# A change to a kernel

A Trainium2 kernel in raw Bass. Each change is traced through the code before it is run; then its result is given, and at the end why.

## The inputs

From the reference program:

~~~python
kernel_name = 'mk_gps_d2_gnn_r64_6ef481'
~~~

The reference program's inputs, by name, type and shape:

~~~text
x: float32 [128, 512]
src: int32 [2048]
dst: int32 [2048]
edge_weight: float32 [2048]
L0_gnn_W_gcn: float32 [2, 512, 512]
L0_gnn_b_gcn: float32 [2, 512]
L0_gnn_W_mlp: float32 [2, 512, 512]
L0_gnn_b_mlp: float32 [2, 512]
L0_mix_Wq: float32 [512, 512]
L0_mix_Wkv: float32 [1024, 512]
L0_ffn_Wg: float32 [512, 8]
L0_ffn_W1: float32 [8, 512, 1024]
L0_ffn_b1: float32 [8, 1024]
L0_ffn_W2: float32 [8, 1024, 512]
L0_ffn_b2: float32 [8, 512]
L1_gnn_W: float32 [512, 512]
L1_gnn_b: float32 [512]
L1_gnn_diffusion_weights: float32 [4]
L1_mix_W_qkv: float32 [512, 1536]
L1_mix_W_out: float32 [512, 512]
L1_mix_b_out: float32 [512]
L1_ffn_gate_w: float32 [512, 16]
L1_ffn_routing_bias: float32 [16]
L1_ffn_w1: float32 [16, 512, 1365]
L1_ffn_w2: float32 [16, 512, 1365]
L1_ffn_w3: float32 [16, 1365, 512]
L1_ffn_sw1: float32 [512, 1365]
L1_ffn_sw2: float32 [512, 1365]
L1_ffn_sw3: float32 [1365, 512]
~~~

## The kernel

This version passes the check below. Parts that the changes do not touch are left out, as marked.

~~~python
import numpy as np
import concourse.bass as bass
from concourse import mybir
ALU = mybir.AluOpType
ACT = mybir.ActivationFunctionType
AX_X = mybir.AxisListType.X
F32 = mybir.dt.float32
F32R = mybir.dt.float32r
I32 = mybir.dt.int32
P = 128
D = 512
KT = D // P
EDGES = 2048
ET = EDGES // P
EQ = 4
HEADS = 8
DH = D // HEADS
PAIRS = HEADS // 2
PW = 2 * (DH + 1)
E0 = 8
F0 = 1024
TOP0 = max(P * 2 // E0, 1)
EG = P // TOP0
GROUPS = E0 // EG
# ... lines 25 to 28 left out
NE = E1 + 1
CHUNK = [(0, 512), (512, 512), (1024, F1 - 1024)]
NC = len(CHUNK)
FT = -(-F1 // P)
JOIN = 3
JOINED = NE // JOIN * JOIN - (NE % JOIN == 0) * JOIN
assert NE - JOINED == 2
ALONE = JOIN
CARRY = [F1 * j // P * P for j in range(1, JOIN)]
CARRY = [0] + [F1 * j - c for j, c in zip(range(1, JOIN), CARRY)] + [0]
TILES = [(F1 + CARRY[j]) // P for j in range(JOIN - 1)] + [-(-(F1 + CARRY[JOIN - 1]) // P), FT]
LAST_ROWS = [P] * (JOIN - 1) + [F1 + CARRY[JOIN - 1] - (TILES[JOIN - 1] - 1) * P, F1 - (FT - 1) * P]
H_COLS = max(FT * P, F1 + max(CARRY))
DOWN = [[(0, 3), (3, 3), (6, 3), (9, n - 9)] for n in TILES]
HT_CHUNK = [[(0, 4), (4, 4), (8, n - 8)] for n in TILES]
W3_UNITS = len(DOWN[0])
UNITS = 2 * KT + W3_UNITS
SLOTS = 5
SMALL = (3 * ET, 2 * KT, 4, KT * E0, KT * E1, E1)
SETS = 2 * GROUPS * CHUNKS0
PAIRS_N = 6
SLOT = 3 * D
LN_EPS = 1e-5
ATT_EPS = 1e-6
LEAK = 0.01
TINY = 1e-37
HALF = [slice(0, D // 2), slice(D // 2, D)]
HALF_T = [slice(0, KT // 2), slice(KT // 2, KT)]
def even(n):
    return n + n % 2
def up32(n):
    return -(-n // 32) * 32
def gps_kernel(nc, x, small_in, gcn_w, mlp_w, mlp_b, wq0, wk0, wv0, w1_0, b1_0, w2_0, b2_0,
               gnn_w, gnn_b, wq1, wk1, wv1, wout, bout, w1, w2, sw1, sw2, w3, out):
    base = up32(nc.sbuf_base)
    size_set = KT * EG * D * 4
    at_d = base + SLOTS * size_set + 32
    size_w = KT * D * 4
    size_pair = 2 * SLOT * 4
    def slot_at(i):
        return base + size_set * i
    def place(name, shape, dt, at):
        return nc.alloc_sbuf_tensor_at(name, shape, dt, offset=at)
    class Cursor:
        def __init__(self, at):
            self.at = at
        def __call__(self, name, shape, dt=F32):
            t = place(name, shape, dt, self.at)
            self.at += up32(int(np.prod(shape[1:])) * 4)
            return t
    w_set = [place(f"w_set{i}", [P, KT, EG, D], F32, slot_at(i)) for i in range(SLOTS)]
# ... lines 80 to 108 left out
    s_hi = [place(f"s_hi{i}", [P, SLOT], F32R, at) for i, at in enumerate(pair_at)]
    s_lo = [place(f"s_lo{i}", [P, SLOT], F32R, at + SLOT * 4) for i, at in enumerate(pair_at)]
# ... lines 111 to 115 left out
    x3 = x0
    xn = d("xn", [P, D])
# ... lines 118 to 136 left out
    def part(i):
        return small_sb[:, sum(SMALL[:i]):sum(SMALL[:i + 1])]
# ... lines 139 to 159 left out
    x1_total, minus_mean3, x3_squares = sums[:, 1:2], sums[:, 6:7], sums[:, 7:8]
# ... lines 161 to 171 left out
    hT_hi = d("hT_hi", [P, FT, P], F32R)
    hT_lo = d("hT_lo", [P, FT, P], F32R)
# ... lines 174 to 202 left out
    ps = nc.alloc_psum_tensor("ps", [P, 8, 512], F32)
    def bank(i):
        return ps[:, i, :]
    def tiles(i):
        return ps[:, i, :].rearrange("p (t n) -> p t n", t=KT)
    def row_of(i):
        return ps[:, i:i + NC, :].rearrange("p b n -> p (b n)")[:, 0:F1]
    def half_tiles(i, b):
        return ps[:, i + b, HALF[0]].rearrange("p (t n) -> p t n", t=KT // 2)
    def half_bank(i):
        return ps[:, i, HALF[0]]
    x2_ps = [half_bank(4), half_bank(7)]
    unit_1_ps = [half_bank(2), half_bank(3)]
    wout_halves = [ps[:, 2, 0:1 + D // 2], half_bank(6)]
    x_halves = [ps[:, i, HALF[0]].rearrange("p (t n) -> p t n", t=KT // 2) for i in (0, 6)]
    mix_halves = [ps[:, i, HALF[0]].rearrange("p (t n) -> p t n", t=KT // 2) for i in (0, 7)]
    mean2_ps = ps[:, 5, 0:2]
    GATE = slice(even(F1), even(F1) + E1)
    gate1_out = ps[:, 2, even(F1) - 2 * D:even(F1) - 2 * D + E1]
    def both_halves(i):
        return ps[:, i:i + 2, HALF[0]].rearrange("p b (t n) -> p b t n", t=KT // 2)
    def poly_bank(k):
        return bank(6 - k % 2)[:, 3 * P:4 * P]
    def sem(name):
        return nc.alloc_semaphore(name)
    ld_x, ld_small, ld_rows = sem("ld_x"), sem("ld_small"), sem("ld_rows")
    ld_k, ld_q, ld_v, ld_gnn_w, ld_wout = sem("ld_k"), sem("ld_q"), sem("ld_v"), sem("ld_gnn_w"), sem("ld_wout")
    ld_gcn = [sem(f"ld_gcn{i}") for i in range(2)]
    ld_mlp = [sem(f"ld_mlp{i}") for i in range(2)]
    ld_b, ld_l1_rows = sem("ld_b"), sem("ld_l1_rows")
    ld_set = [[sem(f"ld_set{i}_{t}") for t in range(KT)] for i in range(SLOTS)]
    ld_up = [[sem(f"ld_w{w}_{k}") for k in range(KT)] for w in (1, 2)]
    ld_down = [sem(f"ld_w3_{u}") for u in range(W3_UNITS)]
    consts = sem("consts")
    pool_seq = sem("pool_seq")
    seq = sem("seq")
    var_ready, rstd_ready = sem("var_ready"), sem("rstd_ready")
    deg_ready, dinv_ready = sem("deg_ready"), sem("dinv_ready")
    xn_ready, xnT_ps, xnT_ready = sem("xn_ready"), sem("xnT_ps"), sem("xnT_ready")
    hot_ready, hot_used = sem("hot_ready"), sem("hot_used")
    adj1_ready, adjT_ps, adjT_ready = sem("adj1_ready"), sem("adjT_ps"), sem("adjT_ready")
    y_ps, y_ready = sem("y_ps"), sem("y_ready")
    q_ps, k_ps, v_ps = sem("q_ps"), sem("k_ps"), sem("v_ps")
    negq_ready, negk_ready, expq_ready, expk_ready = (sem(n) for n in ("negq_ready", "negk_ready", "expq_ready", "expk_ready"))
    qphi_ready, kphi_ready, v_ready = sem("qphi_ready"), sem("kphi_ready"), sem("v_ready")
    scale_ps, xsT_ready = sem("scale_ps"), sem("xsT_ready")
    kv_ps, kv_ready, att_ps, mix_ready = sem("kv_ps"), sem("kv_ready"), sem("att_ps"), sem("mix_ready")
    ah_ps, ah_ready, gcn_ps, gcn_ready = sem("ah_ps"), sem("ah_ready"), sem("gcn_ps"), sem("gcn_ready")
    mlp_ps, leak_ready, gnn_ready = sem("mlp_ps"), sem("leak_ready"), sem("gnn_ready")
    gate0_ps, max0_ready, exp0_ready, probs_ready = sem("gate0_ps"), sem("max0_ready"), sem("exp0_ready"), sem("probs_ready")
    probs_bc, rank_seq = sem("probs_bc"), sem("rank_seq")
    poly_ps, poly_ready = sem("poly_ps"), sem("poly_ready")
    tok_ready, hot_gate_ready, gather_ps, exT_ready = sem("tok_ready"), sem("hot_gate_ready"), sem("gather_ps"), sem("exT_ready")
    gateT_ps, scatter_ready = sem("gateT_ps"), sem("scatter_ready")
    mid_ready, midT_ps, midT_ready = sem("mid_ready"), sem("midT_ps"), sem("midT_ready")
    ffn_used, unit_ps, unit_ready, ffn0_ps, x2_ready = (sem(n) for n in ("ffn_used", "unit_ps", "unit_ready", "ffn0_ps", "x2_ready"))
    mean2_ps_ready, poly_sums_ps, poly_sums_ready = sem("mean2_ps_ready"), sem("poly_sums_ps"), sem("poly_sums_ready")
    ld_gnn_b, scaled_poly_ready, zT_ps, zT_ready = sem("ld_gnn_b"), sem("scaled_poly_ready"), sem("zT_ps"), sem("zT_ready")
    x1_ready, x1_total_ready, squares_ready, gate_parts = (sem(n) for n in ("x1_ready", "x1_total_ready", "squares_ready", "gate_parts"))
    wout_sum_ready = sem("wout_sum_ready")
    gnn1_ps, mixT_ps, mixT_ready, wout_ps = sem("gnn1_ps"), sem("mixT_ps"), sem("mixT_ready"), sem("wout_ps")
    x_hi_ready, x_lo_ready = sem("x_hi_ready"), sem("x_lo_ready")
    negmax1_ready, exp1_ready, weights_ready = sem("negmax1_ready"), sem("exp1_ready"), sem("weights_ready")
    hi_ready, lo_ready, used, pads = sem("hi_ready"), sem("lo_ready"), sem("used"), sem("pads")
    act_ready, h_ready, carry_ready = sem("act_ready"), sem("h_ready"), sem("carry_ready")
    hT_ps, hT_hi_ready, hT_lo_ready = sem("hT_ps"), sem("hT_hi_ready"), sem("hT_lo_ready")
    out_ready, out_stored = sem("out_ready"), sem("out_stored")
    N_CONSTS = 7
    RANK_STEPS = 4
    def row(v):
        return v.rearrange("(a n) -> a n", a=1)
    def set_no(g, r, w):
        return 2 * CHUNKS0 * g + CHUNKS0 * w + r
    def loads_of(n):
        return 16 * (n // SLOTS + 1)
    def used_of(n, t):
        return KT * n + t + 1
    def kind_of(e):
        return e % JOIN if e < JOINED else ALONE
    def unit_w1(e, k):
        return k if isinstance(e, int) and e == 0 else UNITS * e - KT + k
    def unit_w2(e, k):
        if isinstance(e, int) and e == 0:
            return unit_w1(0, KT + k)
        if isinstance(e, int) and e == NE - 1:
            return unit_w1(e, KT + 1 + k)
        return UNITS * e - KT + 2 * KT + k
    def unit_w3(e, u):
        if isinstance(e, int) and e == NE - 2:
            return unit_w1(NE - 1, KT if u == 0 else 2 * KT + u)
        if isinstance(e, int) and e == NE - 1:
            return unit_w1(e, 3 * KT + u)
        return UNITS * e + UNITS + u
    def pair_of_w1(e, k):
        return (k if isinstance(e, int) and e == 0 else k - KT) % PAIRS_N
    def pair_of_w2(e, k):
        if isinstance(e, int) and e in (0, NE - 1):
            return pair_of_w1(e, unit_w2(e, k) - unit_w1(e, 0))
        return (k + KT) % PAIRS_N
    def pair_of_w3(e, u):
        if isinstance(e, int) and e >= NE - 2:
            return pair_of_w1(NE - 1, unit_w3(e, u) - unit_w1(NE - 1, 0))
        return u % PAIRS_N
    block = nc.Block()
    with block as blk:
        @blk.sync
        def _(sp):
            sp.dma_start(x0[:], x).then_inc(ld_x, 16)
            sp.dma_start(wk0_sb[:], wk0).then_inc(ld_k, 16)
            sp.dma_start(wq0_sb[:], wq0).then_inc(ld_q, 16)
            sp.dma_start(gcn0_sb[:], gcn_w[0]).then_inc(ld_gcn[0], 16)
            sp.dma_start(wv0_sb[:], wv0).then_inc(ld_v, 16)
            sp.dma_start(mlp0_sb[:], mlp_w[0]).then_inc(ld_mlp[0], 16)
            sp.dma_start(gcn1_sb[:], gcn_w[1]).then_inc(ld_gcn[1], 16)
            sp.dma_start(mlp1_sb[:], mlp_w[1]).then_inc(ld_mlp[1], 16)
            def load_set(g, r, w, t):
                slot = set_no(g, r, w) % SLOTS
                source = (w1_0, w2_0)[w]
                sp.dma_start(w_set[slot][:, t], source[g, r, :, t]).then_inc(ld_set[slot][t], 16)
            for r in range(CHUNKS0):
                for t in range(KT):
                    load_set(0, r, 0, t)
                if r == 0:
                    sp.wait_ge(hot_used, ET // EQ)
            for t in range(KT):
                load_set(0, 0, 1, t)
            sp.wait_ge(k_ps, 1)
            load_set(0, 1, 1, 0)
            sp.wait_ge(q_ps, 1)
            load_set(0, 1, 1, 1)
            sp.wait_ge(y_ps, 1)
            load_set(0, 1, 1, 2)
            sp.wait_ge(v_ps, 1)
            load_set(0, 1, 1, 3)
            sp.wait_ge(mlp_ps, 1)
            load_set(1, 0, 0, 0)
            sp.wait_ge(gcn_ps, 2)
# ... lines 340 to 343 left out
            for g, r, w in ((1, 1, 0), (1, 0, 1), (1, 1, 1)):
                for t in range(KT):
                    sp.wait_ge(ffn_used, used_of(set_no(g, r, w) - SLOTS, t))
                    load_set(g, r, w, t)
            for t, (to, w, landed) in enumerate(((wk1_sb, wk1, ld_k), (wq1_sb, wq1, ld_q), (wv1_sb, wv1, ld_v),
                                                 (gnn_w_sb, gnn_w, ld_gnn_w))):
                sp.wait_ge(ffn_used, used_of(set_no(0, 1, 1), t))
                sp.dma_start(to[:], w).then_inc(landed, 16)
            sp.wait_ge(ffn_used, used_of(set_no(1, 0, 0), 1))
            sp.dma_start(wout_sb[:, :, 2:2 + D], wout).then_inc(ld_wout, 16)
            def load_up(raw, landed, w, k):
                sp.dma_start(raw[k][:], w[P * k:P * k + P, :]).then_inc(landed[k], 16)
            def load_down(e, u, kind):
                t0, n = DOWN[kind][u]
                w = w3[bass.ds(e, 1)].rearrange("a p t n -> (a p) t n")
                sp.dma_start(w3_raw[u][:, 0:n], w[:, t0:t0 + n]).then_inc(ld_down[u], 16)
            def one(w, i):
                return w[bass.ds(i, 1)].rearrange("a r n -> (a r) n")
            def next_w1(e):
                for k in range(KT):
                    sp.wait_ge(lo_ready, unit_w1(e - 1, k) + 1)
                    load_up(w1_raw, ld_up[0], one(w1, e - 1), k)
            def next_w2(e):
                for k in range(KT):
                    sp.wait_ge(lo_ready, unit_w2(e - 1, k) + 1)
                    load_up(w2_raw, ld_up[1], one(w2, e - 1), k)
            def next_w3(e, kind):
                for u in range(W3_UNITS):
                    sp.wait_ge(lo_ready, unit_w3(e - 1, u) + 1)
                    load_down(e, u, kind)
            sp.wait_ge(unit_ps, 2)
            sp.dma_start(bout_all[:], row(bout).to_broadcast([P, D])).then_inc(ld_l1_rows, 16)
            for k in range(KT):
                load_up(w1_raw, ld_up[0], sw1, k)
            for k in range(KT):
                load_up(w2_raw, ld_up[1], sw2, k)
            for u in range(W3_UNITS):
                load_down(0, u, kind_of(0))
            next_w1(1)
            next_w2(1)
            next_w1(2)
            next_w3(1, kind_of(1))
            next_w2(2)
            with sp.Fori(JOIN, JOINED, JOIN) as e0:
                for j in range(JOIN):
                    e = e0 + j
                    next_w1(e)
                    next_w3(e - 1, (j - 1) % JOIN)
                    next_w2(e)
            for e in range(JOINED, NE - 1):
                next_w1(e)
                next_w3(e - 1, kind_of(e - 1))
                next_w2(e)
            next_w1(NE - 1)
            next_w3(NE - 2, kind_of(NE - 2))
            next_w2(NE - 1)
            next_w3(NE - 1, kind_of(NE - 1))
            sp.wait_ge(out_ready, 1)
            sp.dma_start(out, xn[:]).then_inc(out_stored, 16)
            sp.wait_ge(out_stored, 16)
        @blk.gpsimd
        def _(pool):
            pg = nc.gpsimd
            n = [0]
            def then(ins):
                n[0] += 1
                ins.then_inc(pool_seq, 1)
                pool.wait_ge(pool_seq, n[0])
            pg.iota(iota[:], [[1, P]], base=0, channel_multiplier=0, allow_small_or_imprecise_dtypes=True).then_inc(consts, 1)
            pg.memset(neg_half[:], -0.5).then_inc(consts, 1)
            then(pg.memset(ident[:], 0.0))
            pg.affine_select(out=ident[:], in_=ident[:], compare_op=ALU.not_equal, fill=1.0, base=0,
                             pattern=[[-1, P]], channel_multiplier=1).then_inc(consts, 1)
            pg.memset(ones[:], 1.0).then_inc(consts, 1)
            then(pg.memset(below[:], 1.0))
            pg.affine_select(out=below[:], in_=below[:], compare_op=ALU.is_gt, fill=0.0, base=0,
                             pattern=[[-1, P]], channel_multiplier=1).then_inc(consts, 1)
            then(pg.memset(below16[:], 1.0))
            pg.affine_select(out=below16[:], in_=below16[:], compare_op=ALU.is_gt, fill=0.0, base=0,
                             pattern=[[1, E1], [-1, E1]], channel_multiplier=0).then_inc(consts, 1)
            then(pg.memset(group_rows[:], 0.0))
            v = group_rows[:].rearrange("p g (j t) -> p (g j) t", j=EG)
            pg.affine_select(out=v, in_=v, compare_op=ALU.not_equal, fill=1.0, base=0,
                             pattern=[[-1, E0], [0, TOP0]], channel_multiplier=1).then_inc(consts, 1)
            def rsqrt_var(l):
                pool.wait_ge(var_ready, l + 1)
                pg.tensor_tensor(rstd[:], var_eps[:], neg_half[:], ALU.pow).then_inc(rstd_ready, 1)
            pool.wait_ge(consts, 2)
            rsqrt_var(0)
            pool.wait_ge(deg_ready, 1)
            pg.tensor_tensor(deg[:, 1:2], deg[:, 0:1], neg_half[:], ALU.pow).then_inc(dinv_ready, 1)
            rsqrt_var(1)
            rsqrt_var(2)
            def clear_pads(pairs):
                for i in pairs:
                    pg.memset(s_hi[i][:, F1:even(F1)].bitcast(F32), 0.0).then_inc(pads, 1)
                    pg.memset(s_lo[i][:, F1:even(F1)].bitcast(F32), 0.0).then_inc(pads, 1)
            pool.wait_ge(ffn0_ps, 2)
            clear_pads(range(4))
            pool.wait_ge(ld_small, 16)
            for k in range(KT):
                hi, lo = s_hi[pair_of_w1(0, k)][:, GATE], s_lo[pair_of_w1(0, k)][:, GATE]
                pg.tensor_copy(hi, gate1_w[:, k]).then_inc(gate_parts, 1)
                pool.wait_ge(gate_parts, 2 * k + 1)
                pg.tensor_tensor(lo, gate1_w[:, k], hi.bitcast(F32), ALU.subtract).then_inc(gate_parts, 1)
            pool.wait_ge(q_ps, 2)
            clear_pads(range(4, 5))
            pool.wait_ge(gnn1_ps, 1)
            clear_pads(range(5, PAIRS_N))
            rsqrt_var(3)
        @blk.scalar
        def _(act):
# ... lines 456 to 461 left out
            def copy_xnT(l, i):
                act.wait_ge(xnT_ps, l + 1)
                a.copy(xnT[:], tiles(i)).then_inc(xnT_ready, 1)
            def exp_q(l):
                act.wait_ge(negq_ready, l + 1)
                a.activation(neg_q[:], neg_q[:], ACT.Exp).then_inc(expq_ready, 1)
            def exp_k(l):
                act.wait_ge(negk_ready, l + 1)
                a.activation(neg_k[:], neg_k[:], ACT.Exp).then_inc(expk_ready, 1)
            def copy_v(l):
                act.wait_ge(v_ps, l + 1)
                v_in = bank(4).rearrange("p (h v) -> p h v", h=HEADS)
                if l == 0:
                    a.copy(v_aug[:, :, 0:DH], v_in).then_inc(v_ready, 1)
                else:
                    act.wait_ge(rstd_ready, 3)
                    a.activation(v_aug[:, :, 0:DH], v_in, ACT.Copy, scale=rstd[:]).then_inc(v_ready, 1)
            def copy_ah(i):
                act.wait_ge(ah_ps, i + 1)
                a.copy(ahT[:], tiles(1)).then_inc(ah_ready, 1)
            def leaked(layer):
                act.wait_ge(mlp_ps, layer + 1)
                a.mul(leak[:], bank(0), LEAK).then_inc(leak_ready, 1)
# ... lines 485 to 499 left out
            for g in range(GROUPS):
                for r in range(CHUNKS0):
                    act.wait_ge(ffn_used, used_of(set_no(g, r, 0), KT - 1))
                    if CHUNKS0 * g + r > 0:
                        act.wait_ge(midT_ps, CHUNKS0 * g + r)
                    a.activation(mid[:], bank(3 + CHUNKS0 * g + r), ACT.Gelu).then_inc(mid_ready, 1)
                if g == 0:
                    act.wait_ge(ffn_used, used_of(set_no(g, 1, 1), KT - 1))
                    a.activation(unit_out[:], bank(2), ACT.Copy, accum_out=unit_sum[:, 0:1]).then_inc(unit_ready, 1)
            for b in range(2):
                act.wait_ge(unit_ps, b + 1)
                a.activation(unit_out[:, HALF[b]], unit_1_ps[b], ACT.Copy,
                             accum_out=unit_sum[:, 1 + b:2 + b]).then_inc(unit_ready, 1)
# ... lines 513 to 516 left out
            for b in range(2):
                a.copy(x2[:, HALF[b]], x2_ps[b]).then_inc(x2_ready, 1)
            def hi_up(g, pair, raw, landed, e):
                act.wait_ge(landed, 16 * (e + 1))
                if not (isinstance(g, int) and g < PAIRS_N):
                    act.wait_ge(used, g - PAIRS_N + 1)
                a.copy(s_hi[pair][:, 0:F1], raw[:]).then_inc(hi_ready, 1)
            def hi_w1(e, k):
                hi_up(unit_w1(e, k), pair_of_w1(e, k), w1_raw[k], ld_up[0][k], e)
            def hi_w2(e, k):
                hi_up(unit_w2(e, k), pair_of_w2(e, k), w2_raw[k], ld_up[1][k], e)
            def hi_w3(e, u, kind):
                n = DOWN[kind][u][1]
                act.wait_ge(ld_down[u], 16 * (e + 1))
                act.wait_ge(used, unit_w3(e, u) - PAIRS_N + 1)
                a.copy(s_hi[pair_of_w3(e, u)][:, 0:n * D], w3_raw[u][:, 0:n].rearrange("p t n -> p (t n)")).then_inc(hi_ready, 1)
            def silu(e):
                act.wait_ge(used, unit_w1(e, KT - 1) + 1)
                if not (isinstance(e, int) and e == 0):
                    act.wait_ge(h_ready, e)
                else:
                    act.wait_ge(rstd_ready, 4)
                a.activation(act_a[:], row_of(0), ACT.Silu, scale=rstd[:]).then_inc(act_ready, 1)
            def hT_to_hi(e, c, kind):
                act.wait_ge(hT_ps, NC * e + c + 1)
                t0, n = HT_CHUNK[kind][c]
                a.copy(hT_hi[:, t0:t0 + n], tiles(NC + c)[:, 0:n]).then_inc(hT_hi_ready, 1)
            exp_k(1)
            copy_v(1)
# ... lines 546 to 548 left out
            for k in range(KT):
                if k > 1:
                    act.wait_ge(wout_sum_ready, k - 1)
                a.activation((xn, gnn)[k % 2][:], wout_sb[:, k, 2:2 + D], ACT.Copy, accum_out=wout_sum[:, k]).then_inc(wout_sum_ready, 1)
            hi_w1(0, 0)
            exp_q(1)
# ... lines 555 to 560 left out
            act.wait_ge(wout_sum_ready, KT)
            a.activation(xn[:], x1[:], ACT.Copy, accum_out=x1_total).then_inc(x1_total_ready, 1)
            hi_w1(0, 3)
            for b in range(2):
# ... lines 565 to 567 left out
            act.wait_ge(x1_total_ready, 1)
            a.activation(xn[:], x3[:], ACT.Square, scale=D ** -0.5, accum_out=x3_squares).then_inc(squares_ready, 1)
            act.wait_ge(q_ps, 2)
            act.wait_ge(k_ps, 2)
# ... lines 572 to 616 left out
            def last_hT_to_hi(c, u):
                act.wait_ge(used, unit_w3(last - 1, u) + 1)
                hT_to_hi(last, c, ALONE)
            hi_w3(last, 0, ALONE)
# ... lines 621 to 627 left out
        def _(dve):
            v = nc.vector
            n_seq = [0]
            def then(ins):
                n_seq[0] += 1
                ins.then_inc(seq, 1)
                dve.wait_ge(seq, n_seq[0])
            def variance(x_in):
                then(v.bn_stats(stats[:, 0:6], x_in))
                then(v.bn_aggr(mean_var[:], stats[:, 0:6]))
                v.tensor_scalar(var_eps[:], mean_var[:, 1:2], LN_EPS, None, ALU.add).then_inc(var_ready, 1)
            def normalise(l, x_in):
                dve.wait_ge(rstd_ready, l + 1)
                v.tensor_scalar(xn[:], x_in, mean_var[:, 0:1], rstd[:], ALU.subtract, ALU.mult).then_inc(xn_ready, 1)
            def layernorm(l, x_in):
                variance(x_in)
                normalise(l, x_in)
            def half_stats(x_in, b):
                then(v.bn_stats(stats[:, 6 * b:6 * b + 6], x_in))
            def halves_variance(x_in):
                for b in range(2):
                    half_stats(x_in[b], b)
                then(v.bn_aggr(mean_var[:], stats[:]))
                v.tensor_scalar(var_eps[:], mean_var[:, 1:2], LN_EPS, None, ALU.add).then_inc(var_ready, 1)
            def scale_xT():
                dve.wait_ge(scale_ps, 1)
                dve.wait_ge(xnT_ready, 4)
                v.tensor_tensor(xsT[:], xnT[:], bank(2)[:, 0:P].unsqueeze(1).to_broadcast([P, KT, P]),
                                ALU.mult).then_inc(xsT_ready, 1)
            def scaled_keys():
                dve.wait_ge(k_ps, 2)
                v.tensor_scalar(neg_k[:], bank(3), rstd[:], 0.0, ALU.mult, ALU.min).then_inc(negk_ready, 1)
                then(v.tensor_scalar(k_phi[:], bank(3), rstd[:], 0.0, ALU.mult, ALU.max))
                scale_xT()
                dve.wait_ge(expk_ready, 2)
                v.tensor_tensor(k_phi[:], k_phi[:], neg_k[:], ALU.add).then_inc(kphi_ready, 1)
            def negative(ready, i, neg, done):
                dve.wait_ge(*ready)
                v.tensor_scalar(neg[:], bank(i), 0.0, None, ALU.min).then_inc(done, 1)
            def phi(z, ready, i, neg, done):
                dve.wait_ge(*ready)
                v.scalar_tensor_tensor(z, bank(i), 0.0, neg[:], ALU.max, ALU.add).then_inc(done, 1)
            def negative_q(l):
                negative((q_ps, l + 1), 2, neg_q, negq_ready)
            def phi_q(l):
                phi(q_phi[:].rearrange("p a n -> p (a n)"), (expq_ready, l + 1), 2, neg_q, qphi_ready)
            def negative_k(l):
                negative((k_ps, l + 1), 3, neg_k, negk_ready)
            def phi_k(l):
                phi(k_phi[:], (expk_ready, l + 1), 3, neg_k, kphi_ready)
            def keep_diagonal(l):
                dve.wait_ge(kv_ps, l + 1)
                kv = ps[:, 5:7, 0:2 * PW].rearrange("p b (i c) -> p b i c", i=2)
                own = kv_diag[:].rearrange("p (b i) c -> p b i c", i=2)
                for half in range(2):
                    rows, cols = slice(DH * half, DH * half + DH), slice(PW // 2 * half, PW // 2 * half + PW // 2)
                    last = v.tensor_copy(own[rows, :, :, cols], kv[rows, :, :, cols])
                last.then_inc(kv_ready, 1)
# ... lines 686 to 701 left out
            def leaky(layer):
                dve.wait_ge(leak_ready, layer + 1)
                v.tensor_tensor(gnn[:], bank(0), leak[:], ALU.max).then_inc(gnn_ready, 1)
            def gcn_bias(layer):
                dve.wait_ge(gcn_ps, layer + 1)
                v.tensor_tensor(gcnT[:], tiles(7), gcn_bT_sb[:, layer].unsqueeze(2).to_broadcast([P, KT, P]),
                                ALU.add).then_inc(gcn_ready, 1)
            def lo_up(g, pair, raw):
                dve.wait_ge(hi_ready, g + 1)
                v.tensor_tensor(s_lo[pair][:, 0:F1], raw[:], s_hi[pair][:, 0:F1].bitcast(F32), ALU.subtract).then_inc(lo_ready, 1)
            def lo_w1(e, k):
                lo_up(unit_w1(e, k), pair_of_w1(e, k), w1_raw[k])
            def lo_w2(e, k):
                lo_up(unit_w2(e, k), pair_of_w2(e, k), w2_raw[k])
            def lo_w3(e, u, kind):
                n = DOWN[kind][u][1] * D
                dve.wait_ge(hi_ready, unit_w3(e, u) + 1)
                pair = pair_of_w3(e, u)
                v.tensor_tensor(s_lo[pair][:, 0:n], w3_raw[u][:, 0:n // D].rearrange("p t n -> p (t n)"),
                                s_hi[pair][:, 0:n].bitcast(F32), ALU.subtract).then_inc(lo_ready, 1)
            def fill_attention():
                v.memset(kv_diag[:], 0.0)
                v.memset(v_aug[:, :, DH:DH + 1], 1.0)
# ... lines 725 to 736 left out
                def of_edge(t):
                    return t[:, EQ * q:EQ * q + EQ].bitcast(F32).unsqueeze(2).to_broadcast([P, EQ, P])
# ... lines 739 to 757 left out
            v.tensor_scalar(adjT[:], bank(5)[:, 0:P], deg[:, 2:3], None, ALU.mult)
            v.tensor_tensor(cnt[:, 1], bank(5)[:, P:2 * P], cnt[:, 0], ALU.add).then_inc(adjT_ready, 1)
            def power(k):
                dve.wait_ge(poly_ps, k)
                v.tensor_copy(poly_a[:, k], poly_bank(k)).then_inc(poly_ready, 1)
                dve.wait_ge(poly_ready, k + 1)
                then(v.scalar_tensor_tensor(polyT[:], poly_a[:, k], diff_w[:, k:k + 1], polyT[:], ALU.mult, ALU.add))
# ... lines 765 to 781 left out
            dve.wait_ge(poly_ps, 3)
            v.scalar_tensor_tensor(polyT[:], poly_bank(3), diff_w[:, 3:4], polyT[:], ALU.mult, ALU.add).then_inc(poly_ready, 1)
            attended(0)
            dve.wait_ge(mix_ready, 1)
# ... lines 786 to 797 left out
            def choose(g):
# ... lines 799 to 805 left out
                v.tensor_tensor(hot_tok[g][:], iota[:, 0:TOP0].unsqueeze(1).to_broadcast([P, EG, TOP0]),
                                rank0[g][:].unsqueeze(2).to_broadcast([P, EG, TOP0]), ALU.is_equal).then_inc(tok_ready, 1)
                dve.wait_ge(tok_ready, g + 1)
                v.tensor_tensor(hot_gate[g][:], hot_tok[g][:], own.unsqueeze(2).to_broadcast([P, EG, TOP0]),
                                ALU.mult).then_inc(hot_gate_ready, 1)
            def copy_exT(g):
                dve.wait_ge(gather_ps, g + 1)
                v.tensor_copy(exT[g][:], tiles(1)).then_inc(exT_ready, 1)
            def copy_scatter(g):
                dve.wait_ge(gateT_ps, g + 1)
                v.tensor_copy(scatter[g][:], bank(1)[:, 0:P]).then_inc(scatter_ready, 1)
            def copy_midT(g, r):
                dve.wait_ge(midT_ps, CHUNKS0 * g + r + 1)
                v.tensor_copy(midT[r][:], tiles(0)).then_inc(midT_ready, 1)
# ... lines 820 to 835 left out
            for b in range(2):
                dve.wait_ge(ffn0_ps, b + 1)
                v.tensor_scalar(xn[:, HALF[b]], x2_ps[b], mean2, None, ALU.subtract).then_inc(xn_ready, 1)
            halves_variance(x2_ps)
            fill_attention()
# ... lines 841 to 851 left out
            dve.wait_ge(gnn1_ps, 1)
            v.scalar_tensor_tensor(x1[:], bank(1), 0.0, x1[:], ALU.max, ALU.add).then_inc(x1_ready, 1)
            dve.wait_ge(x1_ready, 1)
            lo_w1(0, 0)
# ... lines 856 to 859 left out
            for b in range(2):
                dve.wait_ge(wout_ps, b + 1)
                v.scalar_tensor_tensor(x3[:, HALF[b]], wout_halves[b][:, 1 - b:1 - b + D // 2], minus_mean3, x1[:, HALF[b]],
                                       ALU.add, ALU.add).then_inc(xn_ready, 1)
            v.memset(h[:, F1:even(H_COLS)], 0.0)
            lo_w1(0, 1)
            for b in range(2):
                dve.wait_ge(x_hi_ready, b + 1)
                v.tensor_tensor(xT_lo[:, HALF_T[b]], half_tiles(3, b), xT_hi[:, HALF_T[b]].bitcast(F32),
                                ALU.subtract).then_inc(x_lo_ready, 1)
            lo_w1(0, 2)
            dve.wait_ge(squares_ready, 1)
            v.tensor_scalar(var_eps[:], x3_squares, LN_EPS, None, ALU.add).then_inc(var_ready, 1)
            lo_w1(0, 3)
            def gated(e, kind, carries):
                dve.wait_ge(act_ready, e + 1)
                dve.wait_ge(used, unit_w2(e, KT - 1) + 1)
                if not (isinstance(e, int) and e == 0):
                    dve.wait_ge(hT_ps, NC * e)
                at = CARRY[kind]
                if at:
# ... lines 881 to 885 left out
            def hT_to_lo(e, c, kind):
                dve.wait_ge(hT_hi_ready, NC * e + c + 1)
                t0, n = HT_CHUNK[kind][c]
                v.tensor_tensor(hT_lo[:, t0:t0 + n], tiles(NC + c)[:, 0:n], hT_hi[:, t0:t0 + n].bitcast(F32),
                                ALU.subtract).then_inc(hT_lo_ready, 1)
            def router_max():
                dve.wait_ge(used, unit_w1(0, KT - 1) + 1)
                dve.wait_ge(rstd_ready, 4)
                v.tensor_copy(weights1[:, 0:1], rstd[:])
                then(v.scalar_tensor_tensor(logits1[:], gate1_out, rstd[:], gate1_b, ALU.mult, ALU.add))
                then(v.reduce_max(small[:, 2:3], logits1[:], AX_X))
                v.tensor_scalar(small[:, 0:1], small[:, 2:3], -1.0, None, ALU.mult).then_inc(negmax1_ready, 1)
# ... lines 898 to 934 left out
            def carries_by(e):
                return e // JOIN * (JOIN - 1) + e % JOIN
# ... lines 937 to 946 left out
            lo_w3(last - 1, 0, ALONE)
            hT_to_lo(last - 1, 0, ALONE)
            lo_w2(last, 0)
            hT_to_lo(last - 1, 1, ALONE)
            hT_to_lo(last - 1, 2, ALONE)
            for k in range(1, KT):
                lo_w2(last, k)
            lo_w3(last - 1, 1, ALONE)
            lo_w3(last - 1, 2, ALONE)
            gated(last, ALONE, 0)
            lo_w3(last - 1, 3, ALONE)
            lo_w3(last, 0, ALONE)
            hT_to_lo(last, 0, ALONE)
            lo_w3(last, 1, ALONE)
            hT_to_lo(last, 1, ALONE)
            hT_to_lo(last, 2, ALONE)
            lo_w3(last, 2, ALONE)
            lo_w3(last, 3, ALONE)
            dve.wait_ge(used, unit_w3(last, W3_UNITS - 1) + 1)
            v.scalar_tensor_tensor(xn[:], bank(6), minus_mean3, x3[:], ALU.subtract, ALU.add).then_inc(out_ready, 1)
        @blk.tensor
        def _(pe):
            t_ = nc.tensor
            mm = t_.matmul
            def transpose_x(l, i):
                pe.wait_ge(xn_ready, l + 1)
                for k in range(KT):
                    last = t_.transpose(tiles(i)[:, k], xn[:, P * k:P * k + P], ident[:])
                last.then_inc(xnT_ps, 1)
            def transpose_halves(l, rows, to):
                for b in range(2):
                    pe.wait_ge(xn_ready, 2 * l - 1 + b)
                    for k in range(KT // 2):
                        at = P * (KT // 2 * b + k)
                        last = t_.transpose(to[b][:, k], rows[:, at:at + P], ident[:])
                    last.then_inc(xnT_ps, 1)
            def project_q(w, rows, ms=range(KT)):
                for m in ms:
                    for k in range(KT):
                        last = mm(tiles(2)[:, m], w[:, k, P * m:P * m + P], rows[:, k], start=(k == 0), stop=(k == KT - 1))
                if KT - 1 in ms:
                    last.then_inc(q_ps, 1)
            def project_kv(i, done, w, ks=range(KT)):
                for k in ks:
                    last = mm(bank(i), xnT[:, k], w[:, k], start=(k == 0), stop=(k == KT - 1))
                if KT - 1 in ks:
                    last.then_inc(done, 1)
            def keys_values(l):
                pe.wait_ge(kphi_ready, l + 1)
                pe.wait_ge(v_ready, l + 1)
                for p in range(PAIRS):
                    last = mm(ps[:, 5 + p // 2, PW * (p % 2):PW * (p % 2) + PW], k_phi[:, P * p:P * p + P],
                              v_aug[:, 2 * p:2 * p + 2].rearrange("p h c -> p (h c)"), start=True, stop=True)
                last.then_inc(kv_ps, 1)
            def attend(l):
# ... lines 1002 to 1007 left out
                last.then_inc(att_ps, 1)
            def neighbours(rows, i, done, adj=adjT):
                for k in range(KT):
                    last = mm(tiles(i)[:, k], rows[:, P * k:P * k + P], adj[:], start=True, stop=True)
                last.then_inc(done, 1)
            def count_edges(q):
                pe.wait_ge(hot_ready, q + 1)
                for t in range(EQ):
                    last = mm(bank(7)[:, 0:3 * P], hot_src[q % 2][:, t], hot_dst[q % 2][:, t].rearrange("p a n -> p (a n)"),
                              start=(q == 0 and t == 0), stop=(q == ET // EQ - 1 and t == EQ - 1))
                last.then_inc(hot_used, 1)
            def power(k):
                pe.wait_ge(poly_ready, k)
                if k == 1:
                    last = t_.transpose(poly_bank(1), poly_a[:, 0], ident[:])
                else:
                    last = mm(poly_bank(k), poly_a[:, 0], poly_a[:, k - 1], start=True, stop=True)
                last.then_inc(poly_ps, 1)
# ... lines 1026 to 1033 left out
            def mlp_bias(layer):
                mm(bank(0), ones[0:1, :], mlp_b_row[:, layer], start=True, stop=False)
            def mlp_product(layer):
                pe.wait_ge(ld_mlp[layer], 16)
                pe.wait_ge(gcn_ready, layer + 1)
                for k in range(KT):
                    last = mm(bank(0), gcnT[:, k], mlp_w_sb[layer][:, k], start=False, stop=(k == KT - 1))
                last.then_inc(mlp_ps, 1)
            def bias1(g, r):
                mm(bank(3 + CHUNKS0 * g + r), group_rows[:, g], b1_rows[r][:], start=True, stop=True)
            def bias2(g):
                if g == 0:
                    mm(bank(2), group_rows[:, g], b2_rows[:], start=True, stop=True)
                    return
                for b in range(2):
                    mm(unit_1_ps[b], group_rows[:, g], b2_rows[:, HALF[b]], start=True, stop=True)
            def keep_warm(steps, i):
                for _ in range(steps):
                    mm(tiles(i), ident[:], ones[:].unsqueeze(1).to_broadcast([P, KT, P]), start=True, stop=True)
            def keep_warm_briefly(steps, i):
                for _ in range(steps):
                    mm(tiles(i)[:, 0], ident[:], ones[:], start=True, stop=True)
# ... lines 1056 to 1112 left out
            def gather(g):
                pe.wait_ge(tok_ready, g + 1)
                for k in range(KT):
                    last = mm(tiles(1)[:, k], xn[:, P * k:P * k + P], hot_tok[g][:].rearrange("p j t -> p (j t)"),
                              start=True, stop=True)
                last.then_inc(gather_ps, 1)
            def transpose_gate(g):
                pe.wait_ge(hot_gate_ready, g + 1)
                pe.wait_ge(exT_ready, g + 1)
                t_.transpose(bank(1)[:, 0:P], hot_gate[g][:].rearrange("p j t -> p (j t)"), ident[:]).then_inc(gateT_ps, 1)
            def ffn_up(g, r, t):
                n = set_no(g, r, 0)
                pe.wait_ge(ld_set[n % SLOTS][t], loads_of(n))
                for j in range(EG):
                    own = slice(TOP0 * j, TOP0 * j + TOP0)
                    last = mm(bank(3 + CHUNKS0 * g + r)[own], exT[g][:, t, own], w_set[n % SLOTS][:, t, j], start=False, stop=True,
                              skip_group_check=True)
                last.then_inc(ffn_used, 1)
            def transpose_mid(g, r):
                pe.wait_ge(mid_ready, CHUNKS0 * g + r + 1)
                if CHUNKS0 * g + r > 0:
                    pe.wait_ge(midT_ready, CHUNKS0 * g + r)
                for k in range(KT):
                    last = t_.transpose(tiles(0)[:, k], mid[:, P * k:P * k + P], ident[:])
                last.then_inc(midT_ps, 1)
            def ffn_down(g, r, t):
                n = set_no(g, r, 1)
                pe.wait_ge(ld_set[n % SLOTS][t], loads_of(n))
                for j in range(EG):
                    own = slice(TOP0 * j, TOP0 * j + TOP0)
                    last = mm(bank(2)[own], midT[r][:, t, own], w_set[n % SLOTS][:, t, j], start=False, stop=True,
                              skip_group_check=True)
                last.then_inc(ffn_used, 1)
            def ffn_down_halves(r, t):
                n = set_no(1, r, 1)
                final = r == CHUNKS0 - 1 and t == KT - 1
                pe.wait_ge(ld_set[n % SLOTS][t], loads_of(n))
                for b in range(2):
                    for j in range(EG):
                        own = slice(TOP0 * j, TOP0 * j + TOP0)
                        last = mm(unit_1_ps[b][own], midT[r][:, t, own], w_set[n % SLOTS][:, t, j, HALF[b]], start=False, stop=True,
                                  skip_group_check=True)
                    if final:
                        last.then_inc(unit_ps, 1)
                if not final:
                    last.then_inc(ffn_used, 1)
            def scatter_first():
                pe.wait_ge(scatter_ready, 1)
                for b in range(2):
                    mm(x2_ps[b], ident[:], x1[:, HALF[b]], start=True, stop=True)
                    pe.wait_ge(unit_ready, 1)
                    mm(x2_ps[b], scatter[0][:], unit_out[:, HALF[b]], start=False, stop=True, skip_group_check=True)
            def mean_of_x1_and_first():
                mm(mean2_ps, ident[:], sums_first, start=True, stop=True)
                mm(mean2_ps[:, 0:1], scatter[0][:], unit_sum[:, 0:1], start=False, stop=True, skip_group_check=True)
            def scatter_last(b):
                mm(x2_ps[b], scatter[1][:], unit_out[:, HALF[b]], start=False, stop=True, skip_group_check=True).then_inc(ffn0_ps, 1)
            def mean_of_last():
                mm(mean2_ps, scatter[1][:], unit_sum[:, 1:3], start=False, stop=True, skip_group_check=True).then_inc(mean2_ps_ready, 1)
            pe.wait_ge(probs_ready, 1)
            for e in range(E0):
                last = t_.transpose(ps[:, 5 + e // KT, P * (e % KT):P * (e % KT) + P],
                                    probs0[:, e:e + 1].to_broadcast([P, P]), ident[:])
            last.then_inc(probs_bc, 1)
            keep_warm(2, 7)
# ... lines 1178 to 1242 left out
            project_q(wq1_sb, xsT, range(KT // 2, KT))
            def diffused(ks, cols=slice(0, D)):
                for k in ks:
                    last = mm(bank(1)[:, cols], zT[:, k], gnn_w_sb[:, k, cols], start=False, stop=(k == KT - 1 and cols == HALF[1]))
                return last
# ... lines 1248 to 1252 left out
            def transpose_mix(b):
                pe.wait_ge(mix_ready, 2 + b)
                for k in range(KT // 2):
                    at = P * (KT // 2 * b + k)
                    last = t_.transpose(mix_halves[b][:, k], mix[:, at:at + P], ident[:])
                last.then_inc(mixT_ps, 1)
            def project_out(b, ks):
                cols = (slice(1, 2 + D // 2), slice(2 + D // 2, 2 + D))[b]
                for k in ks:
                    last = mm(wout_halves[b], mixT[:, k], wout_sb[:, k, cols], start=(k == 0), stop=(k == KT - 1))
                if KT - 1 in ks:
                    last.then_inc(wout_ps, 1)
            transpose_mix(0)
            diffused(range(3, KT), HALF[1]).then_inc(gnn1_ps, 1)
            pe.wait_ge(ld_wout, 16)
            pe.wait_ge(wout_sum_ready, KT)
# ... lines 1269 to 1275 left out
            transpose_halves(3, x3, [half_tiles(3, b) for b in range(2)])
            def up(g, pair, i, k):
                pe.wait_ge(lo_ready, g + 1)
                if isinstance(g, int) and g == 2:
                    pe.wait_ge(x_hi_ready, 2)
# ... lines 1281 to 1288 left out
                for c0, n in chunks:
                    last = mm(bank(i + c0 // D)[:, 0:n], xT_lo[:, k], hi[:, c0:c0 + n], start=False, stop=(k == KT - 1))
                last.then_inc(used, 1)
            def up_w1(e, k):
                if k == 0 and not (isinstance(e, int) and e == 0):
                    pe.wait_ge(act_ready, e)
                up(unit_w1(e, k), pair_of_w1(e, k), 0, k)
            def up_w2(e, k):
                if k == 0 and not (isinstance(e, int) and e == 0):
                    pe.wait_ge(hT_lo_ready, NC * e)
                up(unit_w2(e, k), pair_of_w2(e, k), NC, k)
            def transpose_h(e, c, kind):
                pe.wait_ge(h_ready, e + 1)
                t0, n = HT_CHUNK[kind][c]
                for t in range(n):
                    last = t_.transpose(tiles(NC + c)[:, t], h[:, P * (t0 + t):P * (t0 + t) + P], ident[:])
                last.then_inc(hT_ps, 1)
            def down(e, u, kind):
                pe.wait_ge(lo_ready, unit_w3(e, u) + 1)
                pair = pair_of_w3(e, u)
                t0, n = DOWN[kind][u]
                for i in range(n):
                    t = t0 + i
                    if u == 0 and i == 0 or t % KT == 0:
                        pe.wait_ge(hT_lo_ready, NC * e + t // KT + 1)
                    rows = LAST_ROWS[kind] if t == TILES[kind] - 1 else P
                    for a, w in ((hT_hi, s_hi), (hT_hi, s_lo), (hT_lo, s_hi)):
                        first = isinstance(e, int) and e == 0 and t == 0 and a is hT_hi and w is s_hi
                        final = isinstance(e, int) and e == NE - 1 and t == FT - 1 and a is hT_lo
                        last = mm(bank(6), a[0:rows, t], w[pair][0:rows, D * i:D * i + D], start=first, stop=final)
                last.then_inc(used, 1)
            pe.wait_ge(pads, 2 * PAIRS_N)
            pe.wait_ge(gate_parts, 2 * KT)
            pe.wait_ge(x_hi_ready, 1)
            for k in range(KT):
                up_w1(0, k)
            for k in range(KT):
                up_w2(0, k)
            def body(e, kind):
                up_w1(e, 0)
                up_w1(e, 1)
                if isinstance(e, int) and e == 1:
                    up_w1(e, 2)
                    transpose_h(e - 1, 0, kind)
                else:
                    transpose_h(e - 1, 0, kind)
                    up_w1(e, 2)
# ... lines 1336 to 1343 left out
            with pe.Fori(2, JOINED - 1, JOIN) as e0:
                for j in range(JOIN):
                    body(e0 + j, (j + 1) % JOIN)
            for e in range(JOINED - 1, NE - 1):
                body(e, kind_of(e - 1))
            last_e = NE - 1
            up_w1(last_e, 0)
            up_w1(last_e, 1)
            transpose_h(last_e - 1, 0, ALONE)
            up_w1(last_e, 2)
            transpose_h(last_e - 1, 1, ALONE)
            up_w1(last_e, 3)
            transpose_h(last_e - 1, 2, ALONE)
            down(last_e - 1, 0, ALONE)
            for k in range(KT):
                up_w2(last_e, k)
            down(last_e - 1, 1, ALONE)
            down(last_e - 1, 2, ALONE)
            transpose_h(last_e, 0, ALONE)
            down(last_e - 1, 3, ALONE)
            transpose_h(last_e, 1, ALONE)
            transpose_h(last_e, 2, ALONE)
            for u in range(W3_UNITS):
                down(last_e, u, ALONE)
def by_tile(w):
    return np.ascontiguousarray(w.reshape(-1, P, w.shape[-1]).transpose(1, 0, 2))
def down_rows(ws):
    full = np.zeros((NE, FT * P, D), ws[0].dtype)
    for e0 in range(0, JOINED, JOIN):
        rows = np.concatenate(ws[e0:e0 + JOIN])
        first = 0
        for j in range(JOIN):
            own = rows[first:first + TILES[j] * P]
            full[e0 + j, :len(own)] = own
            first += TILES[j] * P
    for e in range(JOINED, NE):
        full[e, :F1] = ws[e]
    return full.reshape(NE, FT, P, D).swapaxes(1, 2)
def laid_out(i):
    gcn_w, mlp_w = i["L0_gnn_W_gcn"], i["L0_gnn_W_mlp"]
    wkv, wqkv = i["L0_mix_Wkv"], i["L1_mix_W_qkv"]
    w1_0 = i["L0_ffn_W1"].reshape(GROUPS, EG, KT, P, CHUNKS0, D).transpose(0, 4, 3, 2, 1, 5)
    w2_0 = i["L0_ffn_W2"].reshape(GROUPS, EG, CHUNKS0, KT, P, D).transpose(0, 2, 4, 3, 1, 5)
    small = [i[k].reshape(P, ET).view(np.float32) for k in ("src", "dst", "edge_weight")]
    small += [i["L0_gnn_b_gcn"].reshape(2 * KT, P).T, np.tile(i["L1_gnn_diffusion_weights"], (P, 1))]
    small += [by_tile(i[k]).reshape(P, -1) for k in ("L0_ffn_Wg", "L1_ffn_gate_w")]
    small += [np.tile(i["L1_ffn_routing_bias"], (P, 1))]
# ... lines 1391 to 1403 left out
def kernel(**inputs):
# ... lines 1405 to 1408 left out
    for name, laid in laid_out({k: np.asarray(v) for k, v in inputs.items()}).items():
        a = np.ascontiguousarray(laid)
        arrays[f"in_{name}"] = a
        args.append(nc.dram_tensor(f"in_{name}", a.shape, mybir.dt.from_np(a.dtype), kind="ExternalInput").ap())
    args.append(nc.dram_tensor("out_x", (P, D), F32, kind="ExternalOutput").ap())
# ... lines 1414 to 1417 left out
~~~

## The check

Each version is built for the chip and then run in the instruction-level simulator with its race detector on. The run must end, and the outputs must be finite and agree with the reference within bounds. A version can fail by a data race, a semaphore race, a deadlock, NaN or inf, wrong values, a read of memory that it has not written, or a refusal by the build. The simulator fills memory that was never written with NaN and refuses most reads of bytes that still belong to an earlier tile.

## Change 1, to the kernel above

~~~diff
--- before.py
+++ after.py
@@ -221,6 +221,7 @@
     gate1_out = ps[:, 2, even(F1) - 2 * D:even(F1) - 2 * D + E1]
     def both_halves(i):
         return ps[:, i:i + 2, HALF[0]].rearrange("p b (t n) -> p b t n", t=KT // 2)
+    last_halves = [half_bank(7), half_bank(0)]
     def poly_bank(k):
         return bank(6 - k % 2)[:, 3 * P:4 * P]
     def sem(name):
@@ -266,7 +267,7 @@
     hi_ready, lo_ready, used, pads = sem("hi_ready"), sem("lo_ready"), sem("used"), sem("pads")
     act_ready, h_ready, carry_ready = sem("act_ready"), sem("h_ready"), sem("carry_ready")
     hT_ps, hT_hi_ready, hT_lo_ready = sem("hT_ps"), sem("hT_hi_ready"), sem("hT_lo_ready")
-    out_ready, out_stored = sem("out_ready"), sem("out_stored")
+    last_ps, out_ready, out_stored = sem("last_ps"), sem("out_ready"), sem("out_stored")
     N_CONSTS = 7
     RANK_STEPS = 4
     def row(v):
@@ -318,6 +319,10 @@
             def load_set(g, r, w, t):
                 slot = set_no(g, r, w) % SLOTS
                 source = (w1_0, w2_0)[w]
+                if set_no(g, r, w) == SETS - 1 and t == KT - 1:
+                    for half in HALF:
+                        sp.dma_start(w_set[slot][:, t, :, half], source[g, r, :, t, :, half]).then_inc(ld_set[slot][t], 16)
+                    return
                 sp.dma_start(w_set[slot][:, t], source[g, r, :, t]).then_inc(ld_set[slot][t], 16)
             for r in range(CHUNKS0):
                 for t in range(KT):
@@ -398,9 +403,10 @@
             next_w3(NE - 2, kind_of(NE - 2))
             next_w2(NE - 1)
             next_w3(NE - 1, kind_of(NE - 1))
-            sp.wait_ge(out_ready, 1)
-            sp.dma_start(out, xn[:]).then_inc(out_stored, 16)
-            sp.wait_ge(out_stored, 16)
+            for b in range(2):
+                sp.wait_ge(out_ready, b + 1)
+                sp.dma_start(out[:, HALF[b]], xn[:, HALF[b]]).then_inc(out_stored, 16)
+            sp.wait_ge(out_stored, 32)
         @blk.gpsimd
         def _(pool):
             pg = nc.gpsimd
@@ -962,8 +968,11 @@
             hT_to_lo(last, 2, ALONE)
             lo_w3(last, 2, ALONE)
             lo_w3(last, 3, ALONE)
-            dve.wait_ge(used, unit_w3(last, W3_UNITS - 1) + 1)
-            v.scalar_tensor_tensor(xn[:], bank(6), minus_mean3, x3[:], ALU.subtract, ALU.add).then_inc(out_ready, 1)
+            dve.wait_ge(used, unit_w3(last, W3_UNITS - 2) + 1)
+            then(v.scalar_tensor_tensor(x3[:], bank(6), minus_mean3, x3[:], ALU.subtract, ALU.add))
+            for b in range(2):
+                dve.wait_ge(last_ps, b + 1)
+                v.tensor_tensor(xn[:, HALF[b]], last_halves[b], x3[:, HALF[b]], ALU.add).then_inc(out_ready, 1)
         @blk.tensor
         def _(pe):
             t_ = nc.tensor
@@ -1146,8 +1155,8 @@
             def ffn_down_halves(r, t):
                 n = set_no(1, r, 1)
                 final = r == CHUNKS0 - 1 and t == KT - 1
-                pe.wait_ge(ld_set[n % SLOTS][t], loads_of(n))
                 for b in range(2):
+                    pe.wait_ge(ld_set[n % SLOTS][t], loads_of(n) + (16 * b if final else 0))
                     for j in range(EG):
                         own = slice(TOP0 * j, TOP0 * j + TOP0)
                         last = mm(unit_1_ps[b][own], midT[r][:, t, own], w_set[n % SLOTS][:, t, j, HALF[b]], start=False, stop=True,
@@ -1314,7 +1323,7 @@
                     rows = LAST_ROWS[kind] if t == TILES[kind] - 1 else P
                     for a, w in ((hT_hi, s_hi), (hT_hi, s_lo), (hT_lo, s_hi)):
                         first = isinstance(e, int) and e == 0 and t == 0 and a is hT_hi and w is s_hi
-                        final = isinstance(e, int) and e == NE - 1 and t == FT - 1 and a is hT_lo
+                        final = isinstance(e, int) and e == NE - 1 and u == W3_UNITS - 2 and i == n - 1 and a is hT_lo
                         last = mm(bank(6), a[0:rows, t], w[pair][0:rows, D * i:D * i + D], start=first, stop=final)
                 last.then_inc(used, 1)
             pe.wait_ge(pads, 2 * PAIRS_N)
@@ -1363,8 +1372,20 @@
             down(last_e - 1, 3, ALONE)
             transpose_h(last_e, 1, ALONE)
             transpose_h(last_e, 2, ALONE)
-            for u in range(W3_UNITS):
+            for u in range(W3_UNITS - 1):
                 down(last_e, u, ALONE)
+            u = W3_UNITS - 1
+            pe.wait_ge(lo_ready, unit_w3(last_e, u) + 1)
+            pe.wait_ge(hT_lo_ready, NC * last_e + NC)
+            pair = pair_of_w3(last_e, u)
+            t0, n = DOWN[ALONE][u]
+            for b in range(2):
+                for i in range(n):
+                    rows = LAST_ROWS[ALONE] if t0 + i == FT - 1 else P
+                    for a, w in ((hT_hi, s_hi), (hT_hi, s_lo), (hT_lo, s_hi)):
+                        last = mm(last_halves[b], a[0:rows, t0 + i], w[pair][0:rows, D * i + D // 2 * b:D * i + D // 2 * b + D // 2],
+                                  start=(i == 0 and a is hT_hi and w is s_hi), stop=(i == n - 1 and a is hT_lo))
+                last.then_inc(last_ps, 1)
 def by_tile(w):
     return np.ascontiguousarray(w.reshape(-1, P, w.shape[-1]).transpose(1, 0, 2))
 def down_rows(ws):
~~~

### Trace

1. Hunks in order.
 a. `last_halves = [half_bank(7), half_bank(0)]`: names for columns 0-255 of PSUM banks 7 and 0.
 b. New semaphore `last_ps`.
 c. `load_set`: for set `SETS - 1` and `t == KT - 1`, two DMAs on `HALF`, both incrementing `ld_set[slot][t]` by 16.
 d. SP output: two stores of column halves, `out_ready` 1 and 2, `out_stored` 32.
 e. DVE tail: a partial sum from bank 6 into `x3`, then two adds from `last_halves` into `xn`.
 f. `ffn_down_halves`: the load wait moves inside the `b` loop, with `16 * b` added for the final tile.
 g. `down`: `final` moves to `u == W3_UNITS - 2`.
 h. PE tail: the last w3 unit is computed in two halves in banks 7 and 0, incrementing `last_ps`, with no `used`.

2. Constants. `TOP0` = 32, `EG` = 4, `GROUPS` = 2, and the printed loops `(1, 1, 0), (1, 0, 1), (1, 1, 1)` with bank 3 + `CHUNKS0*g` + r and `midT[r]` fit `CHUNKS0` = 2. So `SETS` = 8. `set_no(1, 1, 1)` = 4 + 2 + 1 = 7 = `SETS - 1`. Its slot is 7 % 5 = 2, shared with set 2 = `set_no(0, 0, 1)`. The split applies to exactly one tile, `t` = 3.

3. Hunk c, semaphore values. Set 2, `t` = 3 brings `ld_set[2][3]` to 16. Before set 7, SP runs `sp.wait_ge(ffn_used, used_of(2, 3))` = 12. PE increments that only after waiting for value 16, so the first load is finished and its slot is consumed. SP then issues two DMAs back to back, with no wait between them: columns 0-255 and columns 256-511 of every expert, each adding 16. The final value is 48. The shapes agree: [P, 4, 256] on both sides, and the two destinations are disjoint.

4. Hunk f, run by hand for n = 7. `loads_of(7)` = 16 * (7 // 5 + 1) = 32. For `r` = 1, `t` = 0, 1, 2, `final` is false, and both trips wait for 32 on single-load semaphores, which is a full count. For `t` = 3, trip b = 0 waits for 32 and reads `w_set[2][:, 3, j, HALF[0]]`. Trip b = 1 waits for 48 and reads `HALF[1]`.

5. Question: does 32 mean that the first half landed? From 16, the wait needs 16 more, and two DMAs in flight can supply as many as 32. The Trainium skill, in "DMA: Bandwidth & Descriptors", states that up to 16 engines finish independently, that completion is not FIFO per issuing engine, and that two DMAs in flight sharing one semaphore can pass a wait meant for the earlier one because the later one's engine completions fill the count. Here 10 increments of the first half and 6 of the second give 32 with part of the first half missing. All 16 from the second half would also do.

6. Question: does another line order the two? SP waits between tiles on `ffn_used`, but the `for half in HALF` loop contains only `dma_start`. Being on the same SP queue is not an ordering of completion. PE waits on nothing else tied to the first half: `midT[r]` and the bias rows come from other engines. So the wait for 32 can be met by different increments. The wait for 48 is sound, since it is the full count. The untouched code has, for example, separate semaphores `ld_gcn[0]` and `ld_gcn[1]`, and reuses `ld_k` only after its earlier load was consumed.

7. The consequence for memory is an unordered SBUF read by the matmul of b = 0 against the first half's write. It stems from the same wait, so the semaphore race is the root.

8. Hunk d. `out_stored` is also shared by two DMAs, but its only wait is for 32, the full sum, so no partial count is used. Each store waits for its own `out_ready` step, both made by in-order DVE instructions. This closes.

9. Hunk g. The last expert has `DOWN[ALONE]` = (0,3), (3,3), (6,3), (9, n-9). Unit u = 2 ends at i = 2 with `hT_lo`, so `stop=True` closes bank 6 there, and PE writes bank 6 no more. DVE waits `used` at `unit_w3(last, 2) + 1`, which that unit's matmul increments.

10. Removed `used` increment for u = 3. The printed waits on `used` for hi copies ask for `unit - PAIRS_N + 1`, at most `unit_w3(last, 3) - 5`, which earlier units supply. The only printed wait on the last value was the DVE one, now replaced. Nothing printed hangs.

11. Hunk h, banks. Bank 0 was last written by `up_w1(last_e, k)` and read by `silu(last)` through `row_of(0)`. `transpose_h(last_e, 0, ALONE)` waits `h_ready` last+1, which follows `gated`'s wait on `act_ready` last+1, so ACT has finished with bank 0. Expert transposes use banks 3-5 and down uses 6; bank 7's layer-1 mix and x2 uses precede PE's expert matmuls. The halves start with `start=True` in separate banks, so neither clears the other's bits. DVE reads bank 7 after `last_ps` 1 while PE writes bank 0: different banks.

12. Hunk h, operands. `pe.wait_ge(hT_lo_ready, NC * last_e + NC)` covers chunk 2, which starts at tile 8 and so includes tiles from 9. `lo_ready` of unit 3 covers both parts of the pair, since lo follows hi. Slices `D * i + 256 * b` cover each row once. Output is 256 fp32 = 1 KiB, within a bank.

13. Hunk e. `then` waits `seq` after the in-place `x3` write, so the adds read finished values. The formula is bank 6 minus `minus_mean3` plus `x3`, then plus the last unit: the same total. Each add takes only one PSUM input. The earlier readers of `x3`, the Square and the transposes, precede expert work.

14. Weighing. The tail split holds at its riskiest access, bank 0, by the `h_ready` wait. The fault is `pe.wait_ge(ld_set[n % SLOTS][t], loads_of(n) + ...)` at b = 0, a partial wait over two concurrent DMAs on `ld_set[2][3]`. The ambiguity exists on every schedule, and a race detector is expected to report it as a semaphore race, with the data race on `w_set` as second choice.

Verdict before the run: it fails with a semaphore race (chance of passing: 7 in 100).

### Result

The version failed with a semaphore race.

~~~text
SemaphoreRace: PE (I-2352) waits for semaphore $125 ld_set2_3 >= 32, which can be met by SP (I-231) (incremented it to 32) and also by SP (I-232) (incremented it to 48): on hardware the wait may pass after either.
~~~

## Trying a fix

Steps 5 and 6 found this fault. In the message, PE's wait is the b = 0 one for `ld_set2_3` >= 32; SP (I-231) and SP (I-232) are the two `HALF` loads, incrementing it to 32 and 48. The repair must give the second half its own count, keeping both loads in flight.

~~~diff
--- before.py
+++ after.py
@@ -232,4 +232,5 @@
     ld_mlp = [sem(f"ld_mlp{i}") for i in range(2)]
     ld_b, ld_l1_rows = sem("ld_b"), sem("ld_l1_rows")
+    ld_last_half = sem("ld_last_half")
     ld_set = [[sem(f"ld_set{i}_{t}") for t in range(KT)] for i in range(SLOTS)]
     ld_up = [[sem(f"ld_w{w}_{k}") for k in range(KT)] for w in (1, 2)]
@@ -321,6 +322,6 @@
                 source = (w1_0, w2_0)[w]
                 if set_no(g, r, w) == SETS - 1 and t == KT - 1:
-                    for half in HALF:
-                        sp.dma_start(w_set[slot][:, t, :, half], source[g, r, :, t, :, half]).then_inc(ld_set[slot][t], 16)
+                    for half, landed in zip(HALF, (ld_set[slot][t], ld_last_half)):
+                        sp.dma_start(w_set[slot][:, t, :, half], source[g, r, :, t, :, half]).then_inc(landed, 16)
                     return
                 sp.dma_start(w_set[slot][:, t], source[g, r, :, t]).then_inc(ld_set[slot][t], 16)
@@ -1157,5 +1158,8 @@
                 final = r == CHUNKS0 - 1 and t == KT - 1
                 for b in range(2):
-                    pe.wait_ge(ld_set[n % SLOTS][t], loads_of(n) + (16 * b if final else 0))
+                    if final and b == 1:
+                        pe.wait_ge(ld_last_half, 16)
+                    else:
+                        pe.wait_ge(ld_set[n % SLOTS][t], loads_of(n))
                     for j in range(EG):
                         own = slice(TOP0 * j, TOP0 * j + TOP0)
~~~

`ld_set[2][3]` now ends at 32 and `ld_last_half` at 16, each wait taking a full count that only one load can complete. The printed list gains one semaphore: with `ld_set2_3` at $125 and numbers given in order, it ends near $242, below 256. `unit_ps` 2 still follows both reads, so later loads stay ordered. The main remaining risk is a fault in the output tail, which the first error may have hidden; its waits trace as sound. Chance of passing: 90 in 100.

The patched version passed the check.

The pass confirms that the wait on `ld_set[2][3]` for 32 now counts one load in flight; the patched version was not run on a chip. The patch cures the fault and adds no order beyond the data: `HALF[0]` can still be read before `HALF[1]` lands. It gives up no part of the change and costs one semaphore. The output tail passed only together with it, and `out_stored` needs no mending, since its one wait takes the full 32.

## Why change 1 failed

A wait on a semaphore that several DMAs in flight increment does not show that any one of them has landed unless it asks for the full sum of their increments. This comes from the Trainium skill's "DMA: Bandwidth & Descriptors". The original kernel met it because set 7, tile 3 was one DMA, for which 32 was the full count. With the wait for less, a chip would be exposed to wrong sums from columns not yet landed (not run).

The trace in hindsight. The forecast of the trace was right, and steps 3 to 6 decided it. One reason is loose: step 13 says that the Square and the transposes precede expert work, but the Square is printed after `hi_w1(0, 3)`, which is already work for expert 0. What protects the late write of `x3` is that DVE, which makes that write, runs `dve.wait_ge(squares_ready, 1)` before its work on the experts' `gated` and down units, so the conclusion of that step stands. Step 11 leaned on lines of `gated` that are left out for where `h_ready` is incremented, and on partly omitted layer-1 uses of bank 7. The patched version keeps the split tail, the early end of the bank 6 group and the pair of stores on `out_stored`, so under this check the doubts about them in steps 8 to 13 are settled; that pass proves nothing about a chip. Step 7's data race was a consequence of the same wait, and the check reports none in the patched version.

To carry over. When one load is split into two DMAs so that the consumer can start on the first part, check whether any wait is for less than the full count of everything in flight on that semaphore; such a partial wait needs a separate semaphore for each part, or a second load that is issued only after the partial wait has passed or after the first load has landed.
